# Key and query projection rebuilt on a packed hi/lo weight layout, with operand copies and the x split moved to GpSimd

A Trainium2 kernel in raw Bass, reviewed for correctness before it was run.

## The reference

~~~python
import numpy as np
import jax
import jax.numpy as jnp
def _softmax(x, axis=-1):
    return jax.nn.softmax(x, axis=axis)
def _gelu(x):
    return jax.nn.gelu(x, approximate=True)
def _silu(x):
    return jax.nn.silu(x)
def _sigmoid(x):
    return jax.nn.sigmoid(x)
def _layernorm(x, axis=-1, eps=1e-5):
    m = jnp.mean(x, axis=axis, keepdims=True)
    v = jnp.var(x, axis=axis, keepdims=True)
    return (x - m) / jnp.sqrt(v + eps)
def _scatter_add(tgt, idx, src, axis=0):
    return tgt.at[idx].add(src)
def _segment_sum(src, seg, n):
    return jax.ops.segment_sum(src, seg, n)
kernel_name = 'mk_conv_seq_d1_conv_nchw256_136b67'
def setup_inputs(seed: int = 0):
    np.random.seed(seed)
    _w = jnp.asarray
    def _rec_inputs():
        import jax
        import jax.numpy as jnp
        _gk = jax.random.key(seed)
        x = -0.0002928 + 1 * jax.random.normal(jax.random.fold_in(_gk, 1), (4, 256, 64, 64), jnp.float32)
        return x
    x = _rec_inputs()
    def _L0_conv_setup():
        import jax, jax.numpy as jnp
        import numpy as np
        B, C, H, W = (4, 256, 64, 64)
        CK = C // 8
        key = jax.random.key(seed)
        ks = jax.random.split(key, 9)
        s = 0.02
        return {'x': jax.random.normal(ks[0], (B, C, H, W), dtype=jnp.float32), 'Wq': jax.random.normal(ks[1], (CK, C), dtype=jnp.float32) * s, 'bq': jnp.zeros((CK,), dtype=jnp.float32), 'Wk': jax.random.normal(ks[2], (CK, C), dtype=jnp.float32) * s, 'bk': jnp.zeros((CK,), dtype=jnp.float32), 'Wv': jax.random.normal(ks[3], (C, C), dtype=jnp.float32) * s, 'bv': jnp.zeros((C,), dtype=jnp.float32), 'gamma': jnp.asarray(0.01, dtype=jnp.float32), 'Wf': jax.random.normal(ks[4], (C, 2 * C), dtype=jnp.float32) * s, 'bf': jnp.zeros((C,), dtype=jnp.float32)}
    _L0_conv_all = _L0_conv_setup()
    _L0_conv_in = {k: v for k, v in _L0_conv_all.items() if k in ('Wq', 'bq', 'Wk', 'bk', 'Wv', 'bv', 'gamma', 'Wf', 'bf', )}
    del _L0_conv_all
    return {
        "x": x,
        "L0_conv_Wq": _L0_conv_in["Wq"],
        "L0_conv_bq": _L0_conv_in["bq"],
        "L0_conv_Wk": _L0_conv_in["Wk"],
        "L0_conv_bk": _L0_conv_in["bk"],
        "L0_conv_Wv": _L0_conv_in["Wv"],
        "L0_conv_bv": _L0_conv_in["bv"],
        "L0_conv_gamma": _L0_conv_in["gamma"],
        "L0_conv_Wf": _L0_conv_in["Wf"],
        "L0_conv_bf": _L0_conv_in["bf"],
    }
def reference(x, L0_conv_Wq, L0_conv_bq, L0_conv_Wk, L0_conv_bk, L0_conv_Wv, L0_conv_bv, L0_conv_gamma, L0_conv_Wf, L0_conv_bf):
    import jax
    import jax.numpy as jnp
    def _L0_conv_ref(x, Wq, bq, Wk, bk, Wv, bv, gamma, Wf, bf):
        import jax, jax.numpy as jnp
        import numpy as np
        B, C, H, W = (4, 256, 64, 64)
        CK = C // 8
        b, c, h, w = x.shape
        n = h * w
        xf = x.reshape(b, c, n)
        q = jnp.einsum('oc,bcn->bon', Wq, xf) + bq[None, :, None]
        k = jnp.einsum('oc,bcn->bon', Wk, xf) + bk[None, :, None]
        v = jnp.einsum('oc,bcn->bon', Wv, xf) + bv[None, :, None]
        d_k = q.shape[1]
        att = jnp.einsum('bdi,bdj->bij', q, k) / jnp.sqrt(jnp.asarray(d_k, x.dtype))
        att = jax.nn.softmax(att, axis=-1)
        out = jnp.einsum('bcj,bij->bci', v, att).reshape(b, c, h, w)
        out = gamma * out
        cat = jnp.concatenate([out, x], axis=1)
        fused = jnp.einsum('oc,bchw->bohw', Wf, cat) + bf[None, :, None, None]
        return fused
    def _gn(v, G=32, eps=1e-5):
        B_, C_, H_, W_ = v.shape
        g = v.reshape(B_, G, C_ // G, H_, W_)
        m = jnp.mean(g, axis=(2, 3, 4), keepdims=True)
        s = jnp.var(g, axis=(2, 3, 4), keepdims=True)
        return ((g - m) / jnp.sqrt(s + eps)).reshape(v.shape)
    def _ln_c(v, eps=1e-6):
        m = jnp.mean(v, axis=1, keepdims=True)
        s = jnp.var(v, axis=1, keepdims=True)
        return (v - m) / jnp.sqrt(s + eps)
    def _ln_t(v, eps=1e-5):
        m = jnp.mean(v, axis=-1, keepdims=True)
        s = jnp.var(v, axis=-1, keepdims=True)
        return (v - m) / jnp.sqrt(s + eps)
    def _to_tokens(v):
        B_, C_, H_, W_ = v.shape
        return v.reshape(B_, C_, H_ * W_).transpose(0, 2, 1)
    def _from_tokens(t, like):
        B_, C_, H_, W_ = like.shape
        return t.transpose(0, 2, 1).reshape(B_, C_, H_, W_)
    x = _L0_conv_ref(x, L0_conv_Wq, L0_conv_bq, L0_conv_Wk, L0_conv_bk, L0_conv_Wv, L0_conv_bv, L0_conv_gamma, L0_conv_Wf, L0_conv_bf)
    return x
_drawn_inputs = setup_inputs
def setup_inputs(seed=0):
    import zlib
    import numpy as np
    out = dict(_drawn_inputs(seed))
    spreads = {'L0_conv_bq': (0.0, 2.0),
     'L0_conv_bk': (0.0, 2.0),
     'L0_conv_bv': (0.0, 2.0),
     'L0_conv_bf': (0.0, 0.1)}
    factors = {'L0_conv_Wq': 25.934, 'L0_conv_Wk': 25.584, 'L0_conv_Wv': 25.517}
    for name, (base, spread) in spreads.items():
        noise = np.random.default_rng([zlib.crc32(name.encode()), seed]).standard_normal(out[name].shape)
        drawn = base * np.exp(spread * noise) if base else spread * noise
        out[name] = jnp.asarray(drawn.astype(out[name].dtype))
    for name, factor in factors.items():
        out[name] = (out[name] * factor).astype(out[name].dtype)
    return out
~~~

## The kernel before

This version passed the check below.

Parts that the change does not touch are left out, as marked.

~~~python
import concourse.bass as bass
from concourse import mybir
from contextlib import ExitStack
F32 = mybir.dt.float32
F32R = mybir.dt.float32r
ALU = mybir.AluOpType
ACT = mybir.ActivationFunctionType
AX_X = mybir.AxisListType.X
P = 128
W = 512
def attention_conv(nc, x, wkqT, wv, wf1T, wf2T, vectors, out):
    IMAGES, C_IN, N = x.shape
    CK = wkqT.shape[1] // 2
    VECTORS = vectors.shape[1]
    KT = C_IN // P
    CHUNKS = N // W
    JT = N // P
    JC = W // P
    I = 256
    BLOCKS = N // I
    IT = I // P
    JQ = 4
    QUADS = JT // JQ
    STEPS = BLOCKS * QUADS
    SLOTS = 12
    AHEAD = 12
    HALVES = 2 * STEPS
    BANKS = 4
    CV = C_IN + 2
    OUTS = 3
    R3 = 3 * CK
    SQ = 32
    GROUPS = P // SQ
    CT = C_IN // SQ
    LANDED = 16 * GROUPS
    SCALE = float(CK) ** -0.5
    assert C_IN == KT * P == 2 * P and R3 == 96 and CHUNKS == 8 and BLOCKS == 16 and QUADS == 8 and OUTS == 3
    BETWEEN = {2: 8, 3: 9, 4: 10, 5: 11}
    MADE = {q: k for k, q in enumerate((0, 1, 8, 2, 9, 3, 10, 4, 11, 5, 6, 7))}
    USES = [len(range(r, BLOCKS, OUTS)) for r in range(OUTS)]
    x_v = x.rearrange("b (k p) n -> b p k n", p=P)
    out_v = out.rearrange("b (c q) n -> b q c n", q=SQ)
    conv_d = nc.dram_tensor("conv_d", (IMAGES, C_IN, N), F32, kind="Internal").ap()
    conv_v = conv_d.rearrange("b (k p) n -> b p k n", p=P)
    conv_q = conv_d.rearrange("b (c q) n -> b q c n", q=SQ)
    with ExitStack() as ctx:
        def sb(name, shape, dt):
            return ctx.enter_context(nc.sbuf_tensor(name, shape, dt))
        def sem(name):
            return ctx.enter_context(nc.semaphore(name))
# ... lines 51 to 67 left out
        top_over = sb("top_over", [P // 2, I // 32], F32)
        top_half = sb("top_half", [P // 2, I // 32], F32)
        top_all = sb("top_all", [P, I // 32], F32)
        inv = sb("inv", [P, IT], F32)
        ident = sb("ident", [P, P], F32)
        wvf_hi = sb("wvf_hi", [P, KT, C_IN], F32R)
        wvf_lo = sb("wvf_lo", [P, KT, C_IN], F32R)
        wf2_hi = sb("wf2_hi", [P, KT, C_IN], F32R)
        wf2_lo = sb("wf2_lo", [P, KT, C_IN], F32R)
        wkq_hi = sb("wkq_hi", [P, KT, 4, CK], F32R)
        wkq_lo = sb("wkq_lo", [P, KT, 4, CK], F32R)
        bkkqq = sb("bkkqq", [P, 1], F32)
        vec = sb("vec", [P, VECTORS], F32)
        bias = sb("bias", [P, KT], F32)
        bv_c, bf_c, gam = vec[:, 0:KT], vec[:, KT:2 * KT], vec[:, 2 * KT:2 * KT + 1]
        bkq = vec[:, 2 * KT + 1:2 * KT + 2]
        wv_raw = raw[:, 8, 0:2]
        wf1_raw = raw[:, 8, 2:4]
        wf2_raw = raw[:, 9, 0:2]
        wkq_raw = raw[:, 9, 2, 0:KT * 2 * CK].rearrange("p (k n) -> p k n", k=KT)
        wkq_twice = raw[:, 9, 2, 0:KT * 2 * CK].rearrange("p (u c) -> p u c", c=CK).unsqueeze(2).broadcast_to(
            (P, KT * 2, 2, CK))
        ps_s = ctx.enter_context(nc.psum_tensor("ps_s", [P, BANKS, 2, I], F32))
        ps_p = ctx.enter_context(nc.psum_tensor("ps_p", [P, 2, W], F32))
        ps_o = ctx.enter_context(nc.psum_tensor("ps_o", [P, 2, W], F32))
        wkq_loaded, wvf_loaded, wf2_loaded = sem("wkq_loaded"), sem("wvf_loaded"), sem("wf2_loaded")
        vec_loaded = sem("vec_loaded")
        wkq_hi_done, wf2_hi_done, wvf_hi_done = sem("wkq_hi_done"), sem("wf2_hi_done"), sem("wvf_hi_done")
        wkq_split, wf2_split, wvf_split = sem("wkq_split"), sem("wf2_split"), sem("wvf_split")
        wvf_ready, id_zeroed, id_made, ones_done = sem("wvf_ready"), sem("id_zeroed"), sem("id_made"), sem("ones_done")
        x_loaded = [sem(f"x_loaded{i}") for i in range(2)]
        x_hi_done, x_split = sem("x_hi_done"), sem("x_split")
        kq_ready, bkq_spread = sem("kq_ready"), sem("bkq_spread")
        k_hi_done, q_hi_done, k_out, q_out = sem("k_hi_done"), sem("q_hi_done"), sem("k_out"), sem("q_out")
        conv_ready, conv_done = sem("conv_ready"), sem("conv_done")
        conv_stored = [sem(f"conv_stored{i}") for i in range(2)]
        v_ready, v_hi_done, v_free = sem("v_ready"), sem("v_hi_done"), sem("v_free")
        s_ready, raw_done, max_done = sem("s_ready"), sem("raw_done"), sem("max_done")
        top_j_done, top_t_done, top_group_done = sem("top_j_done"), sem("top_t_done"), sem("top_group_done")
        half_over, half_done, quarter_over = sem("half_over"), sem("half_done"), sem("quarter_over")
        quarter_done, half_filled, top_all_done = sem("quarter_done"), sem("half_filled"), sem("top_all_done")
        m_done, sub0_half, sub0_done, hi0_half = sem("m_done"), sem("sub0_half"), sem("sub0_done"), sem("hi0_half")
        sub_done, hi_done, p_done, lo_done, pv_done = (
            sem("sub_done"), sem("hi_done"), sem("p_done"), sem("lo_done"), sem("pv_done"))
        o_half_ready = sem("o_half_ready")
        inv_done, o_scaled, o_turned, finished = sem("inv_done"), sem("o_scaled"), sem("o_turned"), sem("finished")
        half_turned, half_finished = sem("half_turned"), sem("half_finished")
        conv_loaded = [sem(f"conv_loaded{i}") for i in range(OUTS)]
        stored = [sem(f"stored{i}") for i in range(OUTS)]
        def span(c):
            return slice(c * W, (c + 1) * W)
        def snap(eng, value):
            return value if isinstance(value, int) else eng.snap(value)
        def store_piece(queue, b, n, i, g):
# ... lines 122 to 144 left out
        def _(sp):
# ... lines 146 to 148 left out
            def store_conv(b, c):
                for ot in range(KT):
                    sp.wait_ge(conv_done, b * (2 * CHUNKS) + (2 * c + ot + 1))
                    sp.dma_start(conv_v[bass.ds(b, 1), :, ot, span(c)].rearrange("b p n -> p (b n)"),
                                 conv_st[:, ot]).then_inc(conv_stored[ot], 16)
# ... lines 154 to 161 left out
            def store(b, n):
                sp.wait_ge(finished, b * BLOCKS + (n + 1))
                for i in range(IT):
                    for g in range(GROUPS):
# ... lines 166 to 171 left out
            def project_image(b):
                for c in range(CHUNKS):
                    if c + 2 < CHUNKS:
                        sp.wait_ge(x_split, b * CHUNKS + (c + 1))
                        load_x(b, c + 2)
                    store_conv(b, c)
            def attend_image(b, last_image):
                if not last_image:
                    for c in range(2):
                        sp.wait_ge(x_split, b * CHUNKS + (CHUNKS - 1 + c))
                        load_x(b + 1, c)
                for i in range(2):
                    sp.wait_ge(conv_stored[i], b * (16 * CHUNKS) + 16 * CHUNKS)
                for n in range(OUTS):
                    load_conv(b, n)
# ... lines 187 to 209 left out
        def _(pe):
            def fold_weights():
# ... lines 212 to 217 left out
                for ot in range(KT):
                    for k in range(KT):
                        last = nc.tensor.matmul(ps_s[:, 0, ot, 0:1], wf1_raw[:, k, ot * P:(ot + 1) * P], bv_c[:, k:k + 1],
                                                start=(k == 0), stop=(k == KT - 1))
                last.then_inc(wvf_ready, 1)
            def warm_up():
                pe.wait_ge(id_made, 1)
                for _ in range(12):
                    nc.tensor.matmul(ps_s[:, 0, 0, 0:P], ident[:], ident[:], start=True, stop=True)
            def product3(dst, a_hi, a_lo, b_hi, b_lo, halfway=None, hi_first=False):
                terms = [(a, b, k) for k in range(KT) for a, b in ((a_hi, b_hi), (a_hi, b_lo), (a_lo, b_hi))]
                if hi_first:
# ... lines 230 to 235 left out
                return last
            def x_hi(c):
                return hi[:, c % 2].rearrange("p (k n) -> p k n", k=KT)
            def x_lo(c):
                return lo[:, c % 2].rearrange("p (k n) -> p k n", k=KT)
            def scores(base, made, jq, n):
                for half in range(2):
# ... lines 243 to 245 left out
                    for jl in range(2):
                        j = jq * JQ + 2 * half + jl
                        last = nc.tensor.matmul(ps_s[:, h % BANKS, jl], keys[:, j * P:(j + 1) * P],
                                                queries[:, bass.ds(n * I, I)], start=True, stop=True)
                    last.then_inc(s_ready, 1)
            def project(b, c, first):
                C = snap(pe, b * CHUNKS + c)
                start = first and c == 0
                finishing = not first and c == 0
                last_chunk = c == CHUNKS - 1
                def project_kq(c, C):
                    if c == 0:
                        pe.wait_ge(x_hi_done, C + 1)
                    else:
                        pe.wait_ge(x_split, C + 1)
                    product3(ps_p[:, 0], lambda k: wkq_hi[:, k], lambda k: wkq_lo[:, k],
                             lambda k: x_hi(c)[:, k, :], lambda k: x_lo(c)[:, k, :],
                             (lambda: pe.wait_ge(x_split, C + 1)) if c == 0 else None, c == 0).then_inc(kq_ready, 1)
                def convolve(dst, ot, halfway=None):
                    product3(dst, lambda k: wf2_hi[:, k, ot * P:(ot + 1) * P],
                             lambda k: wf2_lo[:, k, ot * P:(ot + 1) * P],
                             lambda k: x_hi(c)[:, k, :], lambda k: x_lo(c)[:, k, :], halfway).then_inc(conv_ready, 1)
                def project_values(j):
                    if j % 2 == 0:
                        pe.wait_ge(v_free, C * 2 + (j // 2 + 1))
                    last = product3(ps_o[:, j // 2, (j % 2) * C_IN:(j % 2 + 1) * C_IN],
                                    lambda k: x_hi(c)[:, k, j * P:(j + 1) * P], lambda k: x_lo(c)[:, k, j * P:(j + 1) * P],
                                    lambda k: wvf_hi[:, k], lambda k: wvf_lo[:, k])
                    if j % 2:
                        last.then_inc(v_ready, 1)
                def early_scores(q):
                    scores(b * HALVES, MADE[q], q % QUADS, q // QUADS)
                if last_chunk:
                    pe.wait_ge(k_out, C + 1)
                    early_scores(c)
                    for j in range(JC):
                        project_values(j)
                    pe.wait_ge(q_out, C + 1)
                    convolve(ps_p[:, 0], 0)
                    pe.wait_ge(conv_done, C * 2)
                    convolve(ps_p[:, 1], 1)
                    return
                if start:
                    warm_up()
                    pe.wait_ge(wkq_split, 1)
                elif finishing:
                    pe.wait_ge(lo_done, b * STEPS)
                else:
                    pe.wait_ge(k_out, C)
                project_kq(c, C)
                if start:
                    fold_weights()
                    pe.wait_ge(wf2_split, 1)
                    convolve(ps_p[:, 1], 0)
                    pe.wait_ge(wvf_split, 1)
                    pe.wait_ge(ones_done, 1)
                if finishing:
                    pe.wait_ge(o_scaled, b * (BLOCKS * IT) - 1)
                project_values(0)
                project_values(1)
                if not start:
                    pe.wait_ge(conv_done, C * 2)
                    convolve(ps_p[:, 1], 0)
                if finishing:
                    pe.wait_ge(o_scaled, b * (BLOCKS * IT))
                project_values(2)
                project_values(3)
                pe.wait_ge(k_out, C + 1)
                pe.wait_ge(q_out, C + 1)
                if c in BETWEEN:
                    early_scores(BETWEEN[c])
                if c == CHUNKS - 2:
                    early_scores(c)
                    project_kq(c + 1, C + 1)
                pe.wait_ge(conv_done, C * 2 + 1)
                convolve(ps_p[:, 1], 1)
                if c < CHUNKS - 2:
                    early_scores(c)
            def attend(b, n, r, last_image):
                B = snap(pe, b * BLOCKS + n)
                Q = snap(pe, B * QUADS)
                H = snap(pe, Q * 2)
                first, last_block = isinstance(n, int) and n == 0, isinstance(n, int) and n == BLOCKS - 1
                def scores_ahead(t):
                    if isinstance(n, int) and n * QUADS + t + AHEAD >= STEPS:
                        return
                    a = t + AHEAD
                    for half in range(2):
                        pe.wait_ge(max_done, H + (2 * a + half - BANKS + 1))
                        for jl in range(2):
                            j = a % QUADS * JQ + 2 * half + jl
                            last = nc.tensor.matmul(ps_s[:, (2 * a + half) % BANKS, jl],
                                                    keys[:, j * P:(j + 1) * P],
                                                    queries[:, bass.ds((n + a // QUADS) * I, I)], start=True, stop=True)
                        last.then_inc(s_ready, 1)
                def values(t, i, v, p, width, opens, closes, tiles=range(JQ)):
                    for jl in tiles:
# ... lines 343 to 352 left out
                def trail(t, i):
                    last = values(t, i, val_hi, lo, CV, False, t == QUADS - 1)
                    if i == IT - 1:
                        last.then_inc(pv_done, 1)
                    elif t == QUADS - 1:
                        last.then_inc(o_half_ready, 1)
                def lead_first():
                    pe.wait_ge(hi0_half, b + 1)
                    for two in (range(0, 2), range(2, JQ)):
                        if two[0]:
                            pe.wait_ge(hi_done, Q + 1)
                        for i in range(IT):
                            if two[0] == 0:
                                pe.wait_ge(v_free, b * (2 * CHUNKS) + (2 * CHUNKS + 1 + i))
                            values(0, i, val_hi, hi, CV, True, False, two)
                            values(0, i, val_lo, hi, C_IN, False, False, two)
                for t in range(QUADS):
# ... lines 370 to 384 left out
                    elif t == QUADS - 1:
# ... lines 386 to 389 left out
                        trail(t, 1)
                    else:
                        lead(t, 1)
                        scores_ahead(t)
                        pe.wait_ge(lo_done, Q + (t + 1))
                        trail(t, 0)
                        trail(t, 1)
            images(pe, project, attend, lambda b: None)
        @block.scalar
        def _(act):
            act.dma_start(wkq_raw, wkqT.rearrange("(k p) n -> p k n", p=P)).then_inc(wkq_loaded, 16)
            act.wait_ge(id_made, 1)
            nc.scalar.activation(inv[:, 0:1], ident[:, 0:1], ACT.Exp)
            act.wait_ge(wkq_loaded, 16)
            nc.scalar.activation(wkq_hi[:].rearrange("p k (u r) c -> p (k u) r c", r=2), wkq_twice, ACT.Copy).then_inc(wkq_hi_done, 1)
            def split_x(b, c):
                act.wait_ge(x_loaded[c % 2], b * (8 * CHUNKS) + 16 * (c // 2 + 1))
                nc.scalar.activation(hi[:, c % 2], xf[:, c % 2].rearrange("p k n -> p (k n)"),
                                     ACT.Copy).then_inc(x_hi_done, 1)
            def keep_scores(base, made, slot):
                for half in range(2):
                    act.wait_ge(s_ready, base + (2 * made + half + 1))
                    nc.scalar.activation(raw[:, slot, 2 * half:2 * half + 2], ps_s[:, (2 * made + half) % BANKS],
                                         ACT.Copy).then_inc(raw_done, 1)
            def project(b, c, first):
                C = snap(act, b * CHUNKS + c)
                start = first and c == 0
                finishing = not first and c == 0
                last_chunk = c == CHUNKS - 1
                def kq_hi(c, C):
                    act.wait_ge(kq_ready, C + 1)
                    nc.scalar.activation(keys[0:2 * CK, span(c)], ps_p[0:2 * CK, 0], ACT.Identity,
                                         bias=bkkqq[0:2 * CK]).then_inc(k_hi_done, 1)
                    for to in (0, 2 * CK):
                        last = nc.scalar.activation(queries[to:to + CK, span(c)], ps_p[2 * CK:R3, 0], ACT.Identity,
                                                    bias=bkkqq[2 * CK:R3])
                    last.then_inc(q_hi_done, 1)
                def conv_out(src, ot, C=C):
                    act.wait_ge(conv_ready, C * 2 + (ot + 1))
                    if not start:
                        act.wait_ge(conv_stored[ot], C * 16)
                    nc.scalar.activation(conv_st[:, ot], src, ACT.Identity, bias=bias[:, ot:ot + 1]).then_inc(conv_done, 1)
                def values_out(h):
                    act.wait_ge(v_ready, C * 2 + (h + 1))
                    nc.scalar.activation(val_hi[:, c * JC + 2 * h:c * JC + 2 * h + 2, 0:C_IN],
                                         ps_o[:, h].rearrange("p (j c) -> p j c", j=2), ACT.Copy).then_inc(v_hi_done, 1)
                def early_scores(q):
                    keep_scores(b * HALVES, MADE[q], q)
                if last_chunk:
                    early_scores(c)
                    conv_out(ps_p[:, 1], 1, C - 1)
                    values_out(0)
# ... lines 442 to 453 left out
                if start:
                    split_x(0, 0)
                    act.wait_ge(wf2_loaded, 16)
                    nc.scalar.activation(wf2_hi[:], wf2_raw, ACT.Copy).then_inc(wf2_hi_done, 1)
                    act.wait_ge(vec_loaded, 16)
                    act.wait_ge(bkq_spread, 1)
                kq_hi(c, C)
                if start:
                    act.wait_ge(wvf_ready, 1)
                    nc.scalar.activation(wvf_hi[:], ps_o[:, :, 0:C_IN], ACT.Copy, scale=gam).then_inc(wvf_hi_done, 1)
                    act.wait_ge(wvf_split, 1)
                if finishing:
                    act.wait_ge(pv_done, b * STEPS)
                elif not start:
                    act.wait_ge(conv_ready, C * 2)
                split_x(b, c + 1)
                values_out(0)
                conv_out(ps_p[:, 1], 0)
                values_out(1)
                if c in BETWEEN:
                    early_scores(BETWEEN[c])
                if c == CHUNKS - 2:
                    early_scores(c)
                    kq_hi(c + 1, C + 1)
                else:
                    conv_out(ps_p[:, 1], 1)
                    early_scores(c)
            def exponential_hi(t, slot):
                nc.scalar.activation(hi[:, t % 2], raw[:, slot].rearrange("p j i -> p (j i)"), ACT.Exp,
                                     scale=SCALE).then_inc(hi_done, 1)
            def exponential(Q, t, slot):
                if not (isinstance(Q, int) and Q + t == 0):
                    act.wait_ge(lo_done, Q + t)
                nc.scalar.activation(ps_p[:].rearrange("p h n -> p (h n)"), raw[:, slot].rearrange("p j i -> p (j i)"),
                                     ACT.Exp, scale=SCALE).then_inc(p_done, 1)
            def attend(b, n, r, last_image):
                B = snap(act, b * BLOCKS + n)
                Q = snap(act, B * QUADS)
                H = snap(act, Q * 2)
                first, last_block = isinstance(n, int) and n == 0, isinstance(n, int) and n == BLOCKS - 1
                for t in range(QUADS):
                    if t < QUADS - 1 or not last_block:
                        if first and t == 0:
                            act.wait_ge(conv_ready, b * (2 * CHUNKS) + 2 * CHUNKS)
                        else:
                            act.wait_ge(pv_done, Q + t)
# ... lines 500 to 502 left out
                    elif not last_image:
                        act.wait_ge(pv_done, Q + t)
                        split_x(b + 1, 0)
                    if not (isinstance(n, int) and n * QUADS + t + AHEAD >= STEPS):
                        keep_scores(H, t + AHEAD, (QUADS * r + t) % SLOTS)
            def finish_last(b):
                act.wait_ge(half_finished, IT)
                for g in range(GROUPS // 2, GROUPS):
                    store_piece(act, b - 1, BLOCKS - 1, IT - 1, g)
            images(act, project, attend, finish_last)
        @block.vector
        def _(dve):
            nc.vector.memset(val_hi[:, :, C_IN:CV].bitcast(F32), 1.0).then_inc(ones_done, 1)
            dve.wait_ge(wkq_hi_done, 1)
            nc.vector.tensor_tensor(wkq_lo[:].rearrange("p k (u r) c -> p (k u) r c", r=2), wkq_twice,
                                    wkq_hi[:].bitcast(F32).rearrange("p k (u r) c -> p (k u) r c", r=2), ALU.subtract).then_inc(wkq_split, 1)
            def spread_bkq():
                dve.wait_ge(vec_loaded, 16)
                for g, u in enumerate((0, 0, 1, 1)):
                    last = nc.vector.tensor_copy(bkkqq[g * CK:(g + 1) * CK], bkq[u * CK:(u + 1) * CK])
                last.then_inc(bkq_spread, 1)
            def setup_wf2():
                dve.wait_ge(wf2_hi_done, 1)
                nc.vector.tensor_tensor(wf2_lo[:], wf2_raw, wf2_hi[:].bitcast(F32), ALU.subtract).then_inc(wf2_split, 1)
            def setup_values():
                dve.wait_ge(wvf_hi_done, 1)
                nc.vector.scalar_tensor_tensor(wvf_lo[:], ps_o[:, :, 0:C_IN], gam, wvf_hi[:].bitcast(F32),
                                               ALU.mult, ALU.subtract)
                nc.vector.scalar_tensor_tensor(bias[:], ps_s[:, 0, 0:KT, 0], gam, bf_c, ALU.mult, ALU.add).then_inc(wvf_split, 1)
            dve.sem_inc(v_free, 2)
            def split_x(C, c):
                dve.wait_ge(x_hi_done, C + 1)
                nc.vector.tensor_tensor(lo[:, c % 2], xf[:, c % 2].rearrange("p k n -> p (k n)"), hi[:, c % 2].bitcast(F32),
                                        ALU.subtract).then_inc(x_split, 1)
            def fold_scores(base, made, old, new, halves=(0, 1)):
                for half in halves:
# ... lines 539 to 541 left out
                    if half == 0 and old is None:
                        nc.vector.tensor_copy(top[:, new], scores).then_inc(max_done, 1)
                    else:
                        dve.wait_ge(max_done, base + h)
                        nc.vector.tensor_tensor(top[:, new], scores, top[:, new if half else old],
                                                ALU.max).then_inc(max_done, 1)
            def reduce_top(folded):
                dve.wait_ge(max_done, folded)
                nc.vector.tensor_tensor(top_j[:], top[:, 0, 0], top[:, 0, 1], ALU.max).then_inc(top_j_done, 1)
            def turn_top(B):
                dve.wait_ge(top_j_done, B + 1)
                nc.vector.transpose(top_turned[:], top_j[:]).then_inc(top_t_done, 1)
            def reduce_turned(B):
                dve.wait_ge(top_t_done, B + 1)
                nc.vector.tensor_reduce(top_group[:].unsqueeze(2), top_turned[:].rearrange("p (u k) -> p u k", k=32), AX_X,
                                        ALU.max).then_inc(top_group_done, 1)
            def top_across(B):
                dve.wait_ge(top_group_done, B + 1)
                nc.vector.tensor_copy(top_over[:], top_group[P // 2:P]).then_inc(half_over, 1)
                dve.wait_ge(half_over, B + 1)
                nc.vector.tensor_tensor(top_half[:], top_group[0:P // 2], top_over[:], ALU.max).then_inc(half_done, 1)
                dve.wait_ge(half_done, B + 1)
                nc.vector.tensor_copy(top_over[0:32], top_half[32:64]).then_inc(quarter_over, 1)
                dve.wait_ge(quarter_over, B + 1)
                nc.vector.tensor_tensor(top_all[0:32], top_half[0:32], top_over[0:32], ALU.max).then_inc(quarter_done, 1)
                dve.wait_ge(quarter_done, B + 1)
                nc.vector.tensor_copy(top_all[32:64], top_all[0:32]).then_inc(half_filled, 1)
                dve.wait_ge(half_filled, B + 1)
                nc.vector.tensor_copy(top_all[64:P], top_all[0:64]).then_inc(top_all_done, 1)
            def spread_top(B, r):
                dve.wait_ge(top_all_done, B + 1)
                nc.vector.transpose(top_m[:, r], top_all[:].unsqueeze(2).broadcast_to((P, I // 32, 32))).then_inc(m_done, 1)
            def subtract_first(B):
                dve.wait_ge(m_done, B + 1)
                for half, done in enumerate((sub0_half, sub0_done)):
                    two = raw[:, 0, 2 * half:2 * half + 2]
                    nc.vector.tensor_tensor(two, two, top_m[:, 0].unsqueeze(1).broadcast_to((P, 2, I)),
                                            ALU.subtract).then_inc(done, 1)
            def split_p(Q, t):
                dve.wait_ge(p_done, Q + (t + 1))
                nc.vector.tensor_tensor(lo[:, t % 2], ps_p[:].rearrange("p h n -> p (h n)"), hi[:, t % 2].bitcast(F32),
                                        ALU.subtract).then_inc(lo_done, 1)
            def normalise(B, i, first=False):
                if i == 0:
                    dve.wait_ge(o_half_ready, B + 1)
                else:
                    dve.wait_ge(pv_done, B * QUADS + QUADS)
                nc.vector.reciprocal(inv[:, i:i + 1], ps_o[:, i, C_IN:C_IN + 1]).then_inc(inv_done, 1)
                dve.wait_ge(inv_done, B * IT + (i + 1))
                if i == 0 and not first:
# ... lines 592 to 594 left out
            def turn_out(B):
                dve.wait_ge(o_scaled, (B + 1) * IT)
                nc.vector.transpose(o_turn[:], o_norm[:].rearrange("p i (c q) -> p c i q", q=SQ)).then_inc(o_turned, 1)
            def finish_image(b):
                normalise(b * BLOCKS - 1, 1)
                turn_out(b * BLOCKS - 1)
            def finish_tile(i):
                dve.wait_ge(o_scaled, IMAGES * BLOCKS * IT - IT + i + 1)
                nc.vector.transpose(o_turn[:, :, i], o_norm[:, i].rearrange("p (c q) -> p c q", q=SQ)).then_inc(half_turned, 1)
                dve.wait_ge(half_turned, i + 1)
                last = result[:, (BLOCKS - 1) % OUTS, :, i * SQ:(i + 1) * SQ]
                if i == 0:
                    dve.wait_ge(conv_loaded[0], IMAGES * (LANDED * IT * USES[0]))
                nc.vector.tensor_tensor(last, o_turn[:, :, i], last, ALU.add).then_inc(half_finished, 1)
            def finish_last(b):
                normalise(b * BLOCKS - 1, 1)
                finish_tile(1)
            def project(b, c, first):
                C = snap(dve, b * CHUNKS + c)
                start = first and c == 0
                finishing = not first and c == 0
                last_chunk = c == CHUNKS - 1
                def kq_lo(c, C):
                    dve.wait_ge(k_hi_done, C + 1)
                    nc.vector.scalar_tensor_tensor(keys[2 * CK:R3, span(c)], ps_p[0:CK, 0], bkkqq[0:CK],
                                                   keys[0:CK, span(c)].bitcast(F32), ALU.add,
                                                   ALU.subtract).then_inc(k_out, 1)
                    dve.wait_ge(q_hi_done, C + 1)
                    nc.vector.scalar_tensor_tensor(queries[CK:2 * CK, span(c)], ps_p[2 * CK:R3, 0], bkkqq[2 * CK:R3],
                                                   queries[2 * CK:R3, span(c)].bitcast(F32), ALU.add,
                                                   ALU.subtract).then_inc(q_out, 1)
                def values_lo(h):
                    dve.wait_ge(v_hi_done, C * 2 + (h + 1))
                    j2 = slice(c * JC + 2 * h, c * JC + 2 * h + 2)
                    nc.vector.tensor_tensor(val_lo[:, j2, :], ps_o[:, h].rearrange("p (j c) -> p j c", j=2),
                                            val_hi[:, j2, 0:C_IN].bitcast(F32), ALU.subtract).then_inc(v_free, 1)
                def early_scores(q):
                    fold_scores(b * HALVES, MADE[q], None if q % QUADS == 0 else q // QUADS, q // QUADS)
                if last_chunk:
                    early_scores(c)
                    reduce_top(b * HALVES + 2 * MADE[c] + 2)
                    turn_top(b * BLOCKS)
# ... lines 637 to 644 left out
                if start:
                    spread_bkq()
                    split_x(0, 0)
                    setup_wf2()
                if finishing:
                    finish_image(b)
                kq_lo(c, C)
                if start:
                    setup_values()
                split_x(C + 1, c + 1)
                values_lo(0)
                values_lo(1)
                if c in BETWEEN:
                    early_scores(BETWEEN[c])
                early_scores(c)
                if c == CHUNKS - 2:
                    kq_lo(c + 1, C + 1)
            def attend(b, n, r, last_image):
                B = snap(dve, b * BLOCKS + n)
                Q = snap(dve, B * QUADS)
                H = snap(dve, Q * 2)
                first, last_block = isinstance(n, int) and n == 0, isinstance(n, int) and n == BLOCKS - 1
                for t in range(QUADS):
                    if t == 0 and not first:
                        normalise(B - 1, 1)
                        if not (isinstance(n, int) and n * QUADS + AHEAD > STEPS):
                            fold_scores(H, AHEAD - 1, 0, 0, (1,))
# ... lines 672 to 676 left out
                    if t == QUADS - 1:
                        normalise(B, 0, first)
                        if last_block and last_image:
                            dve.wait_ge(finished, B)
                            finish_tile(0)
                    if t < QUADS - 1 or not last_block:
# ... lines 683 to 698 left out
        def _(pool):
            nc.gpsimd.memset(ident[:], 0.0).then_inc(id_zeroed, 1)
            pool.wait_ge(id_zeroed, 1)
            nc.gpsimd.affine_select(out=ident[:], in_=ident[:], compare_op=ALU.not_equal, fill=1.0, base=0,
                                    pattern=[[-1, P]], channel_multiplier=1).then_inc(id_made, 1)
            def subtract_top(r, slot):
                nc.gpsimd.tensor_tensor(raw[:, slot], raw[:, slot], top_m[:, r].unsqueeze(1).broadcast_to((P, JQ, I)),
                                        ALU.subtract).then_inc(sub_done, 1)
            def add_conv(B, r, loaded):
                pool.wait_ge(o_turned, B + 1)
                pool.wait_ge(conv_loaded[r], loaded)
                nc.gpsimd.tensor_tensor(result[:, r], o_turn[:].rearrange("p c i q -> p c (i q)"), result[:, r],
                                        ALU.add).then_inc(finished, 1)
            def finish_image(b):
                add_conv(b * BLOCKS - 1, 0, b * (LANDED * IT * USES[0]))
            def project(b, c, first):
                if c == 0 and not first:
                    finish_image(b)
                if c == CHUNKS - 1:
                    pool.wait_ge(sub0_done, b + 1)
                    pool.sem_inc(sub_done, 1)
                    subtract_top(0, 1)
            def attend(b, n, r, last_image):
                B = snap(pool, b * BLOCKS + n)
                last_block = isinstance(n, int) and n == BLOCKS - 1
                for t in range(QUADS):
                    slot = (QUADS * r + t + 2) % SLOTS
                    if t == 4 and not (isinstance(n, int) and n == 0):
                        before = (r + OUTS - 1) % OUTS
                        use = (n - 1) // OUTS if isinstance(n, int) else (n - 1 - before) // OUTS
                        add_conv(B - 1, before, b * (LANDED * IT * USES[before]) + (use * (LANDED * IT) + LANDED * IT))
                    if t < QUADS - 2:
                        subtract_top(r, slot)
                    elif not last_block:
                        if t == QUADS - 2:
                            pool.wait_ge(m_done, B + 2)
                        subtract_top((r + 1) % OUTS, slot)
            images(pool, project, attend, lambda b: None)
def kernel(**inputs):
# ... lines 738 to 757 left out
    args = [nc.dram_tensor(name, a.shape, mybir.dt.from_np(a.dtype), kind="ExternalInput").ap()
            for name, a in arrays.items()]
    out = nc.dram_tensor("out", (images, c, h * w), F32, kind="ExternalOutput").ap()
# ... lines 761 to 764 left out
~~~

## The change

The change cuts the key/query projection from six matmuls per chunk to four. The high and low weight parts sit side by side as output columns, so one pass over `x_hi` yields both terms; a second pass over `x_lo` uses weights whose low columns are zero. VectorE then adds the two row groups while it forms the low parts of keys and queries. GpSimd takes over the duplicate high rows and the `lo` half of each x chunk after the first, which relieves ScalarE and VectorE.

~~~diff
--- before.py
+++ after.py
@@ -73,10 +73,11 @@
         wvf_hi = sb("wvf_hi", [P, KT, C_IN], F32R)
         wvf_lo = sb("wvf_lo", [P, KT, C_IN], F32R)
         wf2_hi = sb("wf2_hi", [P, KT, C_IN], F32R)
         wf2_lo = sb("wf2_lo", [P, KT, C_IN], F32R)
-        wkq_hi = sb("wkq_hi", [P, KT, 4, CK], F32R)
-        wkq_lo = sb("wkq_lo", [P, KT, 4, CK], F32R)
+        wkq_both = sb("wkq_both", [P, KT, 2, 2, CK], F32R)
+        wkq_high = sb("wkq_high", [P, KT, 2, 2, CK], F32R)
+        kq_rest = sb("kq_rest", [P, W], F32)
         bkkqq = sb("bkkqq", [P, 1], F32)
         vec = sb("vec", [P, VECTORS], F32)
         bias = sb("bias", [P, KT], F32)
         bv_c, bf_c, gam = vec[:, 0:KT], vec[:, KT:2 * KT], vec[:, 2 * KT:2 * KT + 1]
@@ -84,10 +85,9 @@
         wv_raw = raw[:, 8, 0:2]
         wf1_raw = raw[:, 8, 2:4]
         wf2_raw = raw[:, 9, 0:2]
         wkq_raw = raw[:, 9, 2, 0:KT * 2 * CK].rearrange("p (k n) -> p k n", k=KT)
-        wkq_twice = raw[:, 9, 2, 0:KT * 2 * CK].rearrange("p (u c) -> p u c", c=CK).unsqueeze(2).broadcast_to(
-            (P, KT * 2, 2, CK))
+        wkq_pair = raw[:, 9, 2, 0:KT * 2 * CK].rearrange("p (k u c) -> p k u c", k=KT, u=2)
         ps_s = ctx.enter_context(nc.psum_tensor("ps_s", [P, BANKS, 2, I], F32))
         ps_p = ctx.enter_context(nc.psum_tensor("ps_p", [P, 2, W], F32))
         ps_o = ctx.enter_context(nc.psum_tensor("ps_o", [P, 2, W], F32))
         wkq_loaded, wvf_loaded, wf2_loaded = sem("wkq_loaded"), sem("wvf_loaded"), sem("wf2_loaded")
@@ -97,8 +97,10 @@
         wvf_ready, id_zeroed, id_made, ones_done = sem("wvf_ready"), sem("id_zeroed"), sem("id_made"), sem("ones_done")
         x_loaded = [sem(f"x_loaded{i}") for i in range(2)]
         x_hi_done, x_split = sem("x_hi_done"), sem("x_split")
         kq_ready, bkq_spread = sem("kq_ready"), sem("bkq_spread")
+        k_rest_done, q_rest_done, k_copied, q_copied = sem("k_rest_done"), sem("q_rest_done"), sem("k_copied"), sem("q_copied")
+        kq_seen, wkq_zeroed = sem("kq_seen"), sem("wkq_zeroed")
         k_hi_done, q_hi_done, k_out, q_out = sem("k_hi_done"), sem("q_hi_done"), sem("k_out"), sem("q_out")
         conv_ready, conv_done = sem("conv_ready"), sem("conv_done")
         conv_stored = [sem(f"conv_stored{i}") for i in range(2)]
         v_ready, v_hi_done, v_free = sem("v_ready"), sem("v_hi_done"), sem("v_free")
@@ -253,15 +255,17 @@
                 start = first and c == 0
                 finishing = not first and c == 0
                 last_chunk = c == CHUNKS - 1
                 def project_kq(c, C):
-                    if c == 0:
-                        pe.wait_ge(x_hi_done, C + 1)
-                    else:
-                        pe.wait_ge(x_split, C + 1)
-                    product3(ps_p[:, 0], lambda k: wkq_hi[:, k], lambda k: wkq_lo[:, k],
-                             lambda k: x_hi(c)[:, k, :], lambda k: x_lo(c)[:, k, :],
-                             (lambda: pe.wait_ge(x_split, C + 1)) if c == 0 else None, c == 0).then_inc(kq_ready, 1)
+                    pe.wait_ge(x_hi_done, C + 1)
+                    for k in range(KT):
+                        nc.tensor.matmul(ps_p[:, 0], wkq_both[:, k].rearrange("p u r c -> p (u r c)"), x_hi(c)[:, k, :],
+                                         start=(k == 0), stop=False)
+                    pe.wait_ge(x_split, C + 1)
+                    for k in range(KT):
+                        last = nc.tensor.matmul(ps_p[:, 0], wkq_high[:, k].rearrange("p u r c -> p (u r c)"),
+                                                x_lo(c)[:, k, :], start=False, stop=(k == KT - 1))
+                    last.then_inc(kq_ready, 1)
                 def convolve(dst, ot, halfway=None):
                     product3(dst, lambda k: wf2_hi[:, k, ot * P:(ot + 1) * P],
                              lambda k: wf2_lo[:, k, ot * P:(ot + 1) * P],
                              lambda k: x_hi(c)[:, k, :], lambda k: x_lo(c)[:, k, :], halfway).then_inc(conv_ready, 1)
@@ -276,23 +280,26 @@
                 def early_scores(q):
                     scores(b * HALVES, MADE[q], q % QUADS, q // QUADS)
                 if last_chunk:
                     pe.wait_ge(k_out, C + 1)
+                    pe.wait_ge(k_copied, C + 1)
                     early_scores(c)
                     for j in range(JC):
                         project_values(j)
                     pe.wait_ge(q_out, C + 1)
+                    pe.wait_ge(q_copied, C + 1)
                     convolve(ps_p[:, 0], 0)
                     pe.wait_ge(conv_done, C * 2)
                     convolve(ps_p[:, 1], 1)
                     return
                 if start:
                     warm_up()
                     pe.wait_ge(wkq_split, 1)
+                    pe.wait_ge(wkq_hi_done, 2)
                 elif finishing:
                     pe.wait_ge(lo_done, b * STEPS)
                 else:
-                    pe.wait_ge(k_out, C)
+                    pe.wait_ge(q_out, C)
                 project_kq(c, C)
                 if start:
                     fold_weights()
                     pe.wait_ge(wf2_split, 1)
@@ -309,18 +316,23 @@
                 if finishing:
                     pe.wait_ge(o_scaled, b * (BLOCKS * IT))
                 project_values(2)
                 project_values(3)
-                pe.wait_ge(k_out, C + 1)
-                pe.wait_ge(q_out, C + 1)
                 if c in BETWEEN:
                     early_scores(BETWEEN[c])
                 if c == CHUNKS - 2:
+                    pe.wait_ge(q_out, C + 1)
+                    project_kq(c + 1, C + 1)
+                    pe.wait_ge(k_copied, C + 1)
                     early_scores(c)
-                    project_kq(c + 1, C + 1)
                 pe.wait_ge(conv_done, C * 2 + 1)
                 convolve(ps_p[:, 1], 1)
                 if c < CHUNKS - 2:
+                    pe.wait_ge(k_out, C + 1)
+                    pe.wait_ge(k_copied, C + 1)
+                    if c == 0:
+                        pe.wait_ge(q_out, C + 1)
+                        pe.wait_ge(q_copied, C + 1)
                     early_scores(c)
             def attend(b, n, r, last_image):
                 B = snap(pe, b * BLOCKS + n)
                 Q = snap(pe, B * QUADS)
@@ -400,9 +412,10 @@
             act.dma_start(wkq_raw, wkqT.rearrange("(k p) n -> p k n", p=P)).then_inc(wkq_loaded, 16)
             act.wait_ge(id_made, 1)
             nc.scalar.activation(inv[:, 0:1], ident[:, 0:1], ACT.Exp)
             act.wait_ge(wkq_loaded, 16)
-            nc.scalar.activation(wkq_hi[:].rearrange("p k (u r) c -> p (k u) r c", r=2), wkq_twice, ACT.Copy).then_inc(wkq_hi_done, 1)
+            nc.scalar.activation(wkq_high[:, :, :, 0], wkq_pair, ACT.Copy).then_inc(wkq_hi_done, 1)
+            nc.scalar.activation(wkq_both[:, :, :, 0], wkq_pair, ACT.Copy).then_inc(wkq_hi_done, 1)
             def split_x(b, c):
                 act.wait_ge(x_loaded[c % 2], b * (8 * CHUNKS) + 16 * (c // 2 + 1))
                 nc.scalar.activation(hi[:, c % 2], xf[:, c % 2].rearrange("p k n -> p (k n)"),
                                      ACT.Copy).then_inc(x_hi_done, 1)
@@ -417,14 +430,12 @@
                 finishing = not first and c == 0
                 last_chunk = c == CHUNKS - 1
                 def kq_hi(c, C):
                     act.wait_ge(kq_ready, C + 1)
-                    nc.scalar.activation(keys[0:2 * CK, span(c)], ps_p[0:2 * CK, 0], ACT.Identity,
-                                         bias=bkkqq[0:2 * CK]).then_inc(k_hi_done, 1)
-                    for to in (0, 2 * CK):
-                        last = nc.scalar.activation(queries[to:to + CK, span(c)], ps_p[2 * CK:R3, 0], ACT.Identity,
-                                                    bias=bkkqq[2 * CK:R3])
-                    last.then_inc(q_hi_done, 1)
+                    nc.scalar.activation(keys[0:CK, span(c)], ps_p[0:CK, 0], ACT.Identity,
+                                         bias=bkkqq[0:CK]).then_inc(k_hi_done, 1)
+                    nc.scalar.activation(queries[2 * CK:R3, span(c)], ps_p[2 * CK:R3, 0], ACT.Identity,
+                                         bias=bkkqq[2 * CK:R3]).then_inc(q_hi_done, 1)
                 def conv_out(src, ot, C=C):
                     act.wait_ge(conv_ready, C * 2 + (ot + 1))
                     if not start:
                         act.wait_ge(conv_stored[ot], C * 16)
@@ -472,10 +483,10 @@
                 values_out(1)
                 if c in BETWEEN:
                     early_scores(BETWEEN[c])
                 if c == CHUNKS - 2:
+                    kq_hi(c + 1, C + 1)
                     early_scores(c)
-                    kq_hi(c + 1, C + 1)
                 else:
                     conv_out(ps_p[:, 1], 1)
                     early_scores(c)
             def exponential_hi(t, slot):
@@ -512,11 +523,12 @@
             images(act, project, attend, finish_last)
         @block.vector
         def _(dve):
             nc.vector.memset(val_hi[:, :, C_IN:CV].bitcast(F32), 1.0).then_inc(ones_done, 1)
+            nc.vector.memset(wkq_high[:, :, :, 1].bitcast(F32), 0.0).then_inc(wkq_zeroed, 1)
             dve.wait_ge(wkq_hi_done, 1)
-            nc.vector.tensor_tensor(wkq_lo[:].rearrange("p k (u r) c -> p (k u) r c", r=2), wkq_twice,
-                                    wkq_hi[:].bitcast(F32).rearrange("p k (u r) c -> p (k u) r c", r=2), ALU.subtract).then_inc(wkq_split, 1)
+            nc.vector.tensor_tensor(wkq_both[:, :, :, 1], wkq_pair, wkq_high[:, :, :, 0].bitcast(F32),
+                                    ALU.subtract).then_inc(wkq_split, 1)
             def spread_bkq():
                 dve.wait_ge(vec_loaded, 16)
                 for g, u in enumerate((0, 0, 1, 1)):
                     last = nc.vector.tensor_copy(bkkqq[g * CK:(g + 1) * CK], bkq[u * CK:(u + 1) * CK])
@@ -615,15 +627,21 @@
                 finishing = not first and c == 0
                 last_chunk = c == CHUNKS - 1
                 def kq_lo(c, C):
                     dve.wait_ge(k_hi_done, C + 1)
-                    nc.vector.scalar_tensor_tensor(keys[2 * CK:R3, span(c)], ps_p[0:CK, 0], bkkqq[0:CK],
+                    nc.vector.scalar_tensor_tensor(kq_rest[CK:2 * CK], ps_p[0:CK, 0], bkkqq[0:CK],
                                                    keys[0:CK, span(c)].bitcast(F32), ALU.add,
-                                                   ALU.subtract).then_inc(k_out, 1)
+                                                   ALU.subtract).then_inc(k_rest_done, 1)
+                    dve.wait_ge(k_rest_done, C + 1)
+                    nc.vector.tensor_tensor(keys[2 * CK:R3, span(c)], ps_p[CK:2 * CK, 0], kq_rest[CK:2 * CK],
+                                            ALU.add).then_inc(k_out, 1)
                     dve.wait_ge(q_hi_done, C + 1)
-                    nc.vector.scalar_tensor_tensor(queries[CK:2 * CK, span(c)], ps_p[2 * CK:R3, 0], bkkqq[2 * CK:R3],
+                    nc.vector.scalar_tensor_tensor(kq_rest[R3:P], ps_p[2 * CK:R3, 0], bkkqq[2 * CK:R3],
                                                    queries[2 * CK:R3, span(c)].bitcast(F32), ALU.add,
-                                                   ALU.subtract).then_inc(q_out, 1)
+                                                   ALU.subtract).then_inc(q_rest_done, 1)
+                    dve.wait_ge(q_rest_done, C + 1)
+                    nc.vector.tensor_tensor(queries[CK:2 * CK, span(c)], ps_p[R3:P, 0], kq_rest[R3:P],
+                                            ALU.add).then_inc(q_out, 1)
                 def values_lo(h):
                     dve.wait_ge(v_hi_done, C * 2 + (h + 1))
                     j2 = slice(c * JC + 2 * h, c * JC + 2 * h + 2)
                     nc.vector.tensor_tensor(val_lo[:, j2, :], ps_o[:, h].rearrange("p (j c) -> p j c", j=2),
@@ -650,16 +668,15 @@
                     finish_image(b)
                 kq_lo(c, C)
                 if start:
                     setup_values()
-                split_x(C + 1, c + 1)
                 values_lo(0)
                 values_lo(1)
                 if c in BETWEEN:
                     early_scores(BETWEEN[c])
-                early_scores(c)
                 if c == CHUNKS - 2:
                     kq_lo(c + 1, C + 1)
+                early_scores(c)
             def attend(b, n, r, last_image):
                 B = snap(dve, b * BLOCKS + n)
                 Q = snap(dve, B * QUADS)
                 H = snap(dve, Q * 2)
@@ -710,12 +727,29 @@
                 nc.gpsimd.tensor_tensor(result[:, r], o_turn[:].rearrange("p c i q -> p c (i q)"), result[:, r],
                                         ALU.add).then_inc(finished, 1)
             def finish_image(b):
                 add_conv(b * BLOCKS - 1, 0, b * (LANDED * IT * USES[0]))
+                pool.wait_ge(finished, b * BLOCKS)
             def project(b, c, first):
                 if c == 0 and not first:
                     finish_image(b)
+                C = snap(pool, b * CHUNKS + c)
+                if c > 0:
+                    pool.wait_ge(x_split, C + 1)
+                pool.wait_ge(k_hi_done, C + 1)
+                pool.sem_inc(kq_seen, 1)
+                nc.gpsimd.tensor_copy(keys[CK:2 * CK, span(c)], keys[0:CK, span(c)]).then_inc(k_copied, 1)
+                pool.wait_ge(q_hi_done, C + 1)
+                pool.wait_ge(k_copied, C + 1)
+                pool.sem_inc(kq_seen, 1)
+                nc.gpsimd.tensor_copy(queries[0:CK, span(c)], queries[2 * CK:R3, span(c)]).then_inc(q_copied, 1)
+                if c < CHUNKS - 1:
+                    pool.wait_ge(q_copied, C + 1)
+                    pool.wait_ge(x_hi_done, C + 2)
+                    nc.gpsimd.tensor_tensor(lo[:, (c + 1) % 2], xf[:, (c + 1) % 2].rearrange("p k n -> p (k n)"),
+                                            hi[:, (c + 1) % 2].bitcast(F32), ALU.subtract).then_inc(x_split, 1)
                 if c == CHUNKS - 1:
+                    pool.wait_ge(q_copied, C + 1)
                     pool.wait_ge(sub0_done, b + 1)
                     pool.sem_inc(sub_done, 1)
                     subtract_top(0, 1)
             def attend(b, n, r, last_image):
~~~

## The check

The check is the build for the chip, then a run in the instruction-level simulator with its race detector on. The run must end, and the outputs must be finite and agree with the reference within bounds. The ways it can end:

A. it passes
B. a data race: two accesses to the same memory (SBUF, PSUM or DRAM) that nothing orders, a PSUM bank conflict among them
C. a semaphore race: a wait that different increments can meet, or an increment or clear that is not ordered with a wait and can change what the wait sees
D. deadlock or hang: instructions wait on each other for ever, whether the build finds the cycle, the simulator stops, or the run times out
E. NaN or inf turns up in an output or on the way
F. wrong values: finite, but they differ from the reference by more than the check allows
G. a read of memory that was never written or still holds another tile's data, or an access out of bounds
H. the build refuses the kernel: no space, an operand or instruction that the hardware rules do not allow, or a check of the builder such as low-precision accumulation
I. the chip stops the program with an error

## The review, before the run

**Layout and numerics.** The columns of `wkq_both` run (u r c). PSUM rows 0:32 therefore hold w_hi·x_hi for k, rows 32:64 hold w_lo·x_hi, and rows 64:96 and 96:128 hold the same for q. The `wkq_high` pass adds w_hi·x_lo to the r=0 rows and zero to the others. `kq_rest` is (main + bias − hi), and adding the w_lo rows gives the low part. These are the same three product terms as before. Keys become hi, hi, lo and queries hi, lo, hi, which the 96-row contraction expects.

**`ps_p[:, 0]`.** TensorE writes it, then ScalarE and VectorE read it. The next write waits `pe.wait_ge(q_out, C)`, or `q_out, C + 1` before the chunk-7 projection and before the chunk-7 convolution. `q_out` is VectorE's last read, and it follows `q_hi_done`. While ScalarE reads rows 64:96, VectorE reads rows 0:64. These are different quadrants, which do not collide by the Trainium skill's PSUM page; the old code overlapped in the same way.

**`x_split`, the place of least trust.** Two engines now increment it: VectorE for chunk 0 of each image, GpSimd for chunks 1 to 7.
- Increment 2 follows `k_hi_done` 1, hence `kq_ready` 1, hence TensorE's wait for `x_split` 1.
- Increment 9 on VectorE follows `x_hi_done` 9, which follows `pv_done`, which TensorE reaches after waiting for 8.
- Increment 10 follows `k_hi_done` 9, hence TensorE's wait for 9.

The increments form one chain, so each value has one meaning.

**`lo`, `hi`, `xf`.** GpSimd writes `lo[:, (c+1)%2]` after `x_hi_done, C + 2`. ScalarE reaches that only after `conv_ready, C * 2`, or after `pv_done` at an image boundary, so old readers are finished. SP reloads `xf` after `x_split`, now GpSimd's increment for those chunks.

**Keys and queries.** Early scores 0 to 11 use query blocks 0 and 1, columns 0:512, all in chunk 0. Waiting for `q_out` and `q_copied` at c=0 is therefore enough until chunk 7, which waits for count 8 of both. `BETWEEN` scores at c=2..5 use key chunks 0..3, already waited for. At c=6, `q_out` 7 implies `k_out` 7 because VectorE runs in order. Overwrites in the next image follow `kq_ready`, after TensorE's waits on the copies.

**Deadlock at c=6/7.** TensorE runs project 7, scores 6, convolve, scores 7. ScalarE runs `kq_hi(7)`, keep 6, keep 7. VectorE runs `kq_lo(7)`, fold 6, fold 7. Project 7 needs `x_split` 8, which needs only chunk 6's copies and ScalarE's earlier split. Scores 7 use halves 22 and 23 on four banks, so they need folds 18 and 19, done in chunk 5. There is no cycle. At an image boundary GpSimd's `finish_image` needs `o_turned`, which VectorE makes before `kq_lo`.

**Setup.** The zero memset has no waiter on `wkq_zeroed`, but TensorE waits for `wkq_split`, a later VectorE instruction. `wkq_hi_done` 2 covers the second copy. ScalarE and VectorE write interleaved but disjoint columns. The existing `setup_values` already relies on in-order completion.

**VectorE hazards.** `k_rest_done` and `q_rest_done` order each read of `kq_rest` after its write. Reuse in the next chunk follows `q_out` through TensorE. The added tensor pairs one PSUM and one SBUF input in the same quadrant, so the one-PSUM-input rule holds.

**GpSimd.** It touches SBUF only, as the Trainium skill's GPSIMD page requires. Self-waits on `k_copied`, `q_copied`, `x_split` and `finished` serialise its new work. `kq_seen` is never waited on and is harmless. The residual build risk is float32r outputs and partition-shifted copies on this engine; starts are multiples of 32 and sizes are 32.

**Space.** `kq_rest` adds 2 KiB per partition. An estimate of the rest, with some shapes inferred, is about 202 KiB, giving about 204 of the roughly 208 KiB usable per the Trainium skill's SBUF page. This is tight but fits. Rows read from `kq_rest` and PSUM are always written first.

Chances: A 0.78, B 0.04, C 0.05, D 0.03, E 0.01, F 0.03, G 0.01, H 0.04, I 0.01.
Forecast: A.

## The result

The version passed the check. It also gave the right result on a Trainium2 chip.

## Which parts matter

Each of these was run through the same check:

- the change without its part at lines 654 to 718 (from `split_x(C + 1, c + 1)`) of the kernel before: deadlocked ("DeadlockException: Deadlock detected! / simulate(): machine quiescent with 10 timeline(s) still parked — deadlock: /   core 0 I-10955: parked on SemWait { wait: SyncWait { sync_type: semaphore, id: 151, ant_name: Some("sub0_done"), wait_mode: sem_ge_imm, wait_value: Some(1), wait_reg: None }, receive_overhead_ns: 8 }")

## Why

**The copies on GpSimd.** `k_copied` and `q_copied` each have one incrementer, a `nc.gpsimd.tensor_copy` in GpSimd's `project`. Each rises once per trip, so eight times per image. TensorE waits for `k_copied, C + 1` before every `early_scores(c)`. It waits for `q_copied` at c=0 and c=7.

The run without lines 654 to 718 bears on this. It removed every GpSimd part of the change, both copies among them, and put `split_x(C + 1, c + 1)` back on VectorE, so the x split still had a producer. In code order, TensorE comes to `pe.wait_ge(k_copied, C + 1)` in trip c=0, before its first early scores, and nothing is left to raise that semaphore. VectorE then gets no scores to fold, so it never reaches `subtract_first`, which raises `sub0_done`.

In that run GpSimd has no work in image 0 until `pool.wait_ge(sub0_done, b + 1)` at c=7. The reported wait on `sub0_done` for value 1 fits that place. The message counts 10 parked timelines and names only this wait, without an engine; that TensorE stops at `k_copied` is read from the code.

**`x_split`, now raised by two engines.** Per image it rises once for chunk 0 (on VectorE) and seven times on GpSimd, under `if c < CHUNKS - 1:`. The total stays at eight, so the waits of the form `C + 1` keep their meaning.

The order between the two incrementers comes from a chain. For c=0, GpSimd waits for `k_hi_done, C + 1`. That needs `kq_ready`, which TensorE raises only after `pe.wait_ge(x_split, C + 1)`. GpSimd's increment to 2 therefore cannot come before VectorE's increment to 1. GpSimd's wait for `x_hi_done, C + 2` gives the same order by a second path: ScalarE splits chunk c+1 after `kq_hi(c, C)`, which waits for `kq_ready`.

**Overwriting `ps_p[:, 0]`.** The old per-trip waits for `k_out` and `q_out` are gone from the middle of the trip. The wait before the next projection changed from `k_out, C` to `q_out, C`. The `q_out` increment is VectorE's last read of that bank in the trip. Had `k_out, C` stayed, TensorE could have overwritten rows 64:128 while they were still being read (not run).

**Chunks 6 and 7.** All three engines changed order together. TensorE projects chunk 7 and then scores q=6. ScalarE runs `kq_hi(c + 1, C + 1)` before `early_scores(c)`, and VectorE runs `kq_lo(c + 1, C + 1)` before it. In image 0 the projection waits for `q_out` 7, `x_hi_done` 8 and `x_split` 8. All three come from work in trip c=6 that precedes those steps, so these waits close no cycle. The left-out run also undid VectorE's reorder, but TensorE had stopped at c=0, so it says nothing about that order.

**Reads of query columns.** Early scores use `q // QUADS`, which is 0 or 1, so columns 0:512, all in chunk 0. The waits on `q_out` and `q_copied` at c=0 cover these. Later columns are covered by the c=7 waits, before attention reads them.

**Numbers.** `wkq_both` puts w_hi and w_lo in adjacent 32-column groups, which land in adjacent 32-row groups of the output, and `wkq_high` has zeros in the w_lo columns. Adding `ps_p[CK:2 * CK, 0]` to `kq_rest` restores the same three terms. `kq_rest` is written and read on the same rows, with `k_rest_done` and `q_rest_done` between.

**Not settled.** No run isolates the move of the x split, the change from `k_out` to `q_out`, or the effect of `kq_seen` and of `pool.wait_ge(finished, b * BLOCKS)`. The left-out run shows only that the rest of the change deadlocks without that part as a whole; that the missing increments of the copies are the reason is read from the code. Several waits inside `scores` and `fold_scores` lie in lines left out above.

## On a chip

Consecutive instructions do not order the eight GpSimd cores against each other. The new copies and the split read rows that ScalarE or a DMA wrote, not the output of another GpSimd instruction, and the code's self-waits on `k_copied`, `q_copied` and `x_split` stand between them as well. The kernel also gave the right result on a Trainium2 chip. Nothing shown covers repeated runs or speed.

## The review in hindsight

The forecast of A was right. The deciding step was the `x_split` count: with two incrementers, it showed that "Increment 2 follows `k_hi_done` 1, hence `kq_ready` 1, hence TensorE's wait for `x_split` 1". That closed the semaphore race, the most plausible failure in the change. The trace of chunks 6 and 7 across three engines, with halves 22 and 23 against folds 18 and 19, closed the deadlock suspicion.

One weakness is real. The copies were treated mainly as a matter of ordering keys and queries; the review did not give the increments of `k_copied` and `q_copied` as one per trip against each TensorE wait. The left-out run, which took out both copies among other lines, deadlocked, and the code points to their missing increments. The conclusion does not change, since both copies run unconditionally in every trip of GpSimd's `project`.

The doubt about float32r outputs and shifted copies on GpSimd was left open as a risk under H; the passing build and chip run closed it.

## What to carry to other kernels

When work moves to another engine, list every new semaphore with its incrementer and its waiters, and count both per trip; by the code, a consumer's wait without its producer is what stopped the left-out run. If one semaphore gains a second incrementing engine, look for a chain of waits that fixes the order of the increments. In a run with a part left out, the printed parked instruction may lie far downstream of the missing increment, so trace back to the first wait that cannot be met.
